# A change to a kernel

A Trainium2 kernel in raw Bass. Each change is traced through the code before it is run; then its result is given, and at the end why.

## The inputs

The reference program's inputs, by name, type and shape:

~~~text
L0_attn_hidden_states: float32 [4, 256, 512]
L0_attn_Wqkv: float32 [512, 544]
L0_attn_Wo: float32 [512, 512]
L0_ffn_qweight_gu: uint32 [64, 2752]
L0_ffn_qzeros_gu: uint32 [4, 344]
L0_ffn_scales_gu: float32 [4, 2752]
L0_ffn_g_idx_gu: int32 [512]
L0_ffn_qweight_down: uint32 [172, 512]
L0_ffn_qzeros_down: uint32 [10, 64]
L0_ffn_scales_down: float32 [10, 512]
L0_ffn_g_idx_down: int32 [1376]
~~~

## The kernel

This version passes the check below. Parts that the changes do not touch are left out, as marked.

~~~python
from contextlib import ExitStack
import numpy as np
import concourse.bass as bass
from concourse import mybir
F32 = mybir.dt.float32
F32R = mybir.dt.float32r
I32 = mybir.dt.int32
U8 = mybir.dt.uint8
BF16 = mybir.dt.bfloat16
ALU = mybir.AluOpType
ACT = mybir.ActivationFunctionType
AX_X = mybir.AxisListType.X
P = 128
EPS = 1e-5
STEP = 32
def alibi_slopes(n):
    cp2 = 2 ** int(np.floor(np.log2(n)))
    base = 2.0 ** (-2.0 ** (-(np.log2(cp2) - 3)))
    return [float(np.float32(v)) for v in base ** np.arange(1, n + 1, dtype=np.float64)]
class Steps:
    def __init__(self, eng, sem, base=0):
        self.eng, self.sem, self.base, self.n = eng, sem, base, 0
    def did(self, ins):
        ins.then_inc(self.sem, 1)
        self.n += 1
    def wait(self):
        self.eng.wait_ge(self.sem, self.base + self.n)
def macaron_block(nc, x_in, w_qkv, w_o, qw_gu, qz_gu, sc_gu, gi_gu, qw_d, qz_d, sc_d, gi_d, out):
    B, S, D = x_in.shape
    T = B * S
    HD = (w_qkv.shape[1] - D) // 2
    NH = D // HD
    F = qw_d.shape[0] * 8
    G_GU, G_D = sc_gu.shape[0], sc_d.shape[0]
    TT = T // P
    KT = D // P
    NJ = (F + P - 1) // P
    HALF = 4 * P
    NHALF = T // HALF
    SEC = (0, 3, 7, NJ)
    SECW = (SEC[1] * P, (SEC[2] - SEC[1]) * P, F - SEC[2] * P)
# ... lines 42 to 47 stand in the diff
    assert (D, HD, S, TT % 4, NHALF) == (512, 16, 2 * P, 0, 2)
    def jw(j):
        return min(P, F - j * P)
    x_tiles = x_in.rearrange("b (t p) d -> (b t) p d", p=P)
# ... lines 52 to 57 stand in the diff
              for n, w in enumerate(SECW)]
    q_rows = nc.dram_tensor("q_rows", (B, 2, P, KT * S), F32, kind="Internal").ap()
    slope_rows = nc.dram_tensor("slope_rows", (2, HD, NS * S), F32, kind="Internal").ap()
    d_rows = nc.dram_tensor("down_rows", (G_D, D + D // 4), F32, kind="Internal").ap()
    at = [(nc.sbuf_base + 255) // 256 * 256]
    def place(name, shape, dt, size):
        t = nc.alloc_sbuf_tensor_at(name, shape, dt, offset=at[0])
        n = int(np.prod(shape[1:])) * size
        at[0] += (n + 63) // 64 * 64
# ... lines 67 to 72 stand in the diff
    xn = place("xn", [P, 2, D], F32, 4)
    ident = place("ident", [P, P], F32, 4)
    above = place("above", [P, P], F32, 4)
    ident_b = place("ident_b", [P, P], BF16, 2)
    causal = place("causal", [P, P], BF16, 2)
    pid = place("pid", [P, 4], I32, 4)
    pmask = place("pmask", [P, 8], F32, 4)
    kmask = place("kmask", [P, 2], F32, 4)
    slope = place("slope", [P, 2, NS], F32, 4)
    slope_in = place("slope_in", [P, NS], F32, 4)
# ... lines 83 to 92 left out
    dq_at = at[0]
    raw = place("raw", [P, 3, 2 * P], I32, 4)
    raw_d = place("raw_d", [P, 2, D], I32, 4)
    wf = place("wf", [P, 2, D], F32, 4)
    zs = [place(f"zs{n}", [P, KT, 2, w], U8, 1) for n, w in enumerate(SECW)]
    at[0] = max(at[0], dq_at + 4 * (KT * (D + 9 * HD) + KT * D + KT * S))
    ff_at = at[0] = (at[0] + 255) // 256 * 256
# ... lines 100 to 102 left out
    tail_at = at[0]
# ... lines 104 to 106 left out
    top = at[0]
    at[0] = ff_at
    zw = place("zw", [64, WPR], I32, 4)
    zi = place("zi", [64, F], I32, 4)
    z8 = place("z8", [64, F], U8, 1)
    assert at[0] <= tail_at
    at[0] = dq_at
    wqkv = place("wqkv", [P, KT, D + 9 * HD], F32, 4)
    wo = place("wo", [P, KT, D], F32, 4)
    xa = place("xa", [P, KT, S], F32, 4)
    assert at[0] <= ff_at
    at[0] = ff_at
    pt_b = place("pt_b", [P, 4, 2, S], F32, 4)
    at_t = place("at_t", [P, 2, KT, S], F32, 4)
# ... lines 121 to 127 stand in the diff
    two = place("two", [P, 2, S], F32R, 4)
    far_at = tail_at + 2 * KT * 2 * SECW[1] * 4
    assert at[0] <= far_at
    at[0] = far_at
    qp_b = place("qp_b", [P, NS, S], F32R, 4)
    pt_a = place("pt_a", [P, 4, 2, S], F32, 4)
    pt_far = place("pt_far", [P, 4, 2, P], F32, 4)
# ... lines 135 to 140 stand in the diff
    pt = (pt_a, pt_b)
    assert top <= nc.sbuf_usable_end, (top, nc.sbuf_usable_end)
    ctx = ExitStack()
    with ctx:
        bank = [ctx.enter_context(nc.psum_tensor(f"bank{n}", [P, 512], F32)) for n in range(6)]
        wide = ctx.enter_context(nc.psum_tensor("bank6_7", [P, 1024], F32))
        bank += [wide[:, 0:512], wide[:, 512:1024]]
        acc = bank[0:4]
        gate_ps, up_ps = bank[4], bank[5]
        def sem(name):
            return ctx.enter_context(nc.semaphore(name))
# ... lines 152 to 166 left out
        s_ok = [sem(f"scale_rows_in_dram{n}") for n in range(3)]
        z_ok = [sem(f"zero_rows_in_dram{n}") for n in range(3)]
        d_rows_ok = sem("down_rows_in_dram")
        gathered = [sem(f"rows_gathered{n}") for n in range(3)]
        d_gathered = [sem(f"down_rows_gathered{j}") for j in range(NJ)]
        low4_ok = sem("nibble_mask_ready")
        gu_w = sem("gate_up_weight")
        gu_hi = sem("gate_up_hi_ready")
        gu_lo = sem("gate_up_lo_ready")
        d_w = sem("down_weight")
# ... lines 177 to 182 stand in the diff
        xt_hi = sem("xt_hi_ready")
        xt_lo = sem("xt_lo_ready")
        gate_ok = sem("gate_done")
        up_ok = sem("up_done")
        sil_ok = sem("silu_done")
        h_ok = sem("h_done")
        h_hi = sem("h_hi_ready")
        h_lo = sem("h_lo_ready")
        down_ok = sem("down_done")
        sum_ok = sem("token_tile_summed")
# ... lines 193 to 200 left out
        slopes_ok = sem("slope_table_ready")
        steps_ok = sem("key_steps_ready")
        slopes_wide = sem("slopes_widened")
        slopes_out = sem("slope_rows_in_dram")
        w_zeros = sem("k_weight_gaps_zeroed")
# ... lines 206 to 208 left out
        a_kp = sem("k_rows_ready")
# ... lines 210 to 212 left out
        a_qlo = sem("q_lo_ready")
        q_out = [sem(f"q_rows_in_dram{b}") for b in range(B)]
        q_in = [sem(f"q_rows_placed{b}") for b in range(B)]
        a_s = sem("scores_done")
        a_max = sem("max_ready")
# ... lines 218 to 220 left out
        m_in = [sem(f"max_rows_placed{b}") for b in range(B)]
        a_st = sem("shifted_scores_t_done")
        a_exp = sem("exp_done")
# ... lines 224 to 233 left out
        def tile_no(kind, s, t):
            return {"ffn": 4 * s + t + (8 if s >= 2 else 0), "attn": 8 + 2 * s + t}[kind]
        def jt(s, p):
            return ROWS1[p] if s == 1 else p
        def score_units(b, n):
            first = 2 + n if b == 1 else 4 * n // 3
            count = 1 + (n == 8) if b == 1 else 1 + (n % 3 == 2)
            return [] if b >= B or n > 8 else range(first, first + count)
        def ln_bank(b, t):
            return bank[6 + t] if b == 0 else (bank[7 - t] if b == 1 else bank[t])
        def kv_bank(b):
            return bank[6 + b] if b < 2 else bank[0]
        def q_bank(b, h):
            return bank[6 + h] if b == 0 else (bank[7 - h] if b == 1 else bank[1 - h])
        def out_bank(b, t):
            return bank[6 + t] if b == B - 1 else (bank[1 - t] if b == 0 else bank[t])
        def sums_bank(g):
            return bank[2 + g % 2]
        def normed(b):
            return xa if b == B - 1 else at_t[:, b % 2, :, :]
        def section(j):
            n = 0 if j < SEC[1] else (1 if j < SEC[2] else 2)
            return n, slice((j - SEC[n]) * P, (j - SEC[n]) * P + jw(j))
# ... lines 257 to 264 left out
        def d_weights(part, j):
            return w_d[0:jw(j), j, part, :]
        def tr_bank(s, t):
            return bank[t] if s == 0 else bank[6 + t % 2]
        @block.sync
        def _(sp):
            def load_raw(j):
                if j >= 3:
                    sp.wait_ge(gu_w, j - 2)
                for e in range(2):
                    src = bass.AP(qw_gu.tensor, j * P, [[2 * F, D // 8], [F, 2], [1, jw(j)]])
                    dst = raw[64 * e:64 * e + 64, j % 3, 0:2 * jw(j)].rearrange("p (g n) -> p g n", g=2)
                    sp.dma_start(dst, src).then_inc(raw_in[j % 3], 16)
            def load_raw_d(j):
                if j >= 2:
                    sp.wait_ge(d_w, j - 1)
                src = bass.AP(qw_d.tensor, j * (P // 8) * D, [[D, jw(j) // 8], [0, 8], [1, D]])
# ... lines 282 to 292 left out
            for n in (1, 2):
                cols = z8[0:2 * G_GU, SEC[n] * P:SEC[n] * P + SECW[n]].bitcast(F32)
                sp.dma_start(z_rows[n].rearrange("r (g n) -> (r g) n", g=2), cols).then_inc(z_ok[n], 16)
            sp.wait_ge(z_bytes[2], 1)
            sp.dma_start(d_rows[:, D:D + D // 4], z8[32:32 + G_D, 0:D].bitcast(F32)).then_inc(d_rows_ok, 16)
# ... lines 298 to 307 left out
            qkv_rows = w_qkv.rearrange("(k p) n -> p k n", p=P)
            sp.dma_start(wqkv[:, :, 0:D], qkv_rows[:, :, 0:D]).then_inc(aw_in, 16)
            sp.dma_start(wqkv[:, :, D + 8 * HD:D + 9 * HD], qkv_rows[:, :, D + HD:D + 2 * HD])\
                .then_inc(aw_in, 16)
            for c in (0, 2, 3, 4, 6, 7):
                cols = slice(D + c * HD, D + (c + 1) * HD)
                sp.dma_start(wqkv[:, :, cols], qkv_rows[:, :, D:D + HD]).then_inc(aw_in, 16)
            wo_rows = w_o.rearrange("(m o r) n -> m r o n", m=4, o=NO)
            for m in range(4):
                sp.dma_start(wo[32 * m:32 * m + 32, :, :], wo_rows[m]).then_inc(aw_in, 16)
# ... lines 318 to 323 stand in the diff
            for s in range(2):
                for r, part, rows in ((0, 64 * s, 1), (1, 64 * s + 32, 1), (2, 1, 2), (12, 12, 4)):
# ... lines 326 to 332 stand in the diff
                dst = qp[b][:, :, :].bitcast(F32).rearrange("p h q -> p (h q)")
                for s in range(2):
                    sp.dma_start(dst[64 * s + 16:64 * s + 32, :], slope_rows[s]).then_inc(q_in[b], 16)
            def q_to_dram(b, h):
                sp.wait_ge(a_qhi, 2 * b + h + 1)
                sp.wait_ge(a_qlo, 2 * b + h + 1)
                for part in range(2):
                    sp.dma_start(q_rows[b, part, :, 2 * h * S:2 * (h + 1) * S],
                                 qst[:, part, 2 * h:2 * h + 2, :].bitcast(F32).rearrange("p m q -> p (m q)"))\
                        .then_inc(q_out[b], 16)
            def q_to_rows(b, h):
                sp.wait_ge(q_out[b], 64 if b == 1 else 32 * (h + 1))
                dst = qp[b][:, :, :].bitcast(F32).rearrange("p (o m) q -> p o (m q)", o=NO)
                for s in range(2):
                    for row0, part in ((0, 0), (32, 1), (48, 0)):
                        src = bass.AP(q_rows.tensor, ((2 * b + part) * P + HD * s) * KT * S + 2 * h * S,
                                      [[KT * S, HD], [2 * HD * KT * S, NO], [1, 2 * S]])
                        rows = dst[64 * s + row0:64 * s + row0 + HD, :, 2 * h * S:2 * (h + 1) * S]
                        sp.dma_start(rows, src).then_inc(q_in[b], 16)
# ... lines 352 to 360 left out
            q_to_rows(1, 1)
            sp.wait_ge(up_ok, 2 * NJ)
            constant_rows(2)
            for h in range(2):
                q_to_dram(2, h)
                q_to_rows(2, h)
            sp.wait_ge(a_st, 2 * NU)
            constant_rows(3)
            for h in range(2):
# ... lines 370 to 375 stand in the diff
                n, cols = section(j)
# ... lines 377 to 382 stand in the diff
                sp.wait_ge(x_upd, TT + t + 1)
                sp.dma_start(out_tiles[t], x[:, t, :]).then_inc(stored, 16)
            sp.wait_ge(stored, 16 * TT)
        @block.gpsimd
        def _(pool):
            st = Steps(pool, pool_step)
            st.did(nc.gpsimd.iota(pid[:, 0:1], [[0, 1]], base=0, channel_multiplier=1))
            nc.gpsimd.memset(gidx[:, KT + NJ - 1:KT + NJ], 0).then_inc(gi_zeroed, 1)
            nc.gpsimd.memset(low4[:, :], 15).then_inc(low4_ok, 1)
# ... lines 392 to 396 left out
            nc.gpsimd.affine_select(out=ident[:, :], in_=ident[:, :], compare_op=ALU.not_equal, fill=1.0,
                                    base=0, pattern=[[-1, P]], channel_multiplier=1).then_inc(consts, 1)
            nc.gpsimd.affine_select(out=above[:, :], in_=above[:, :], compare_op=ALU.is_ge, fill=-1e30,
                                    base=0, pattern=[[-1, P]], channel_multiplier=1).then_inc(causal_f, 1)
            def groups(cols, count):
                g, neg = gidx[:, cols], gneg[:, cols]
                st.did(nc.gpsimd.tensor_scalar(neg, g, 0.0, float(count), ALU.is_lt, ALU.mult))
                st.wait()
                st.did(nc.gpsimd.tensor_tensor(g, neg, g, ALU.add))
# ... lines 406 to 415 left out
            def gather_down(j):
                row = bass.IndirectOffsetOnAxis(ap=gidx[0:jw(j), KT + j:KT + j + 1], axis=0)
                dst = w_d[0:jw(j), j, :, :].rearrange("p a n -> p (a n)")[:, 0:D + D // 4].bitcast(F32)
                nc.gpsimd.indirect_dma_start(dst, None, d_rows, row).then_inc(d_gathered[j], 16)
            pool.wait_ge(gi_sel, 2)
            groups(slice(0, KT), G_GU)
# ... lines 422 to 429 left out
            groups(slice(KT, KT + NJ), G_D)
# ... lines 431 to 443 left out
            pool.wait_ge(z_ok[2], 16)
            for kt in range(KT):
                gather_scales(2, kt)
                gather_zeros(2, kt)
            gather_down(3)
            for j in range(4, NJ):
                gather_down(j)
            pool.wait_ge(d_lo, NJ)
            pool.wait_ge(gu_lo, NJ)
# ... lines 453 to 469 stand in the diff
                                  allow_small_or_imprecise_dtypes=True))
            pool.wait_ge(masks_ok, 3)
            st.wait()
            far = vp[:, :, :, :, :].rearrange("p b t u d -> p (b t u d)")[:, 0:S]
            st.did(nc.gpsimd.tensor_scalar(far, kconst[:, :], kmask[:, 0:1], kmask[:, 1:2], ALU.is_ge, ALU.mult))
            st.did(nc.gpsimd.tensor_scalar(kconst[:, :], kconst[:, :], pmask[:, 2:3], pmask[:, 3:4], ALU.mult,
                                           ALU.add))
            st.wait()
            nc.gpsimd.tensor_tensor(kconst[:, :], kconst[:, :], far, ALU.add).then_inc(k_base, 1)
            pool.wait_ge(k_base, 1)
            nc.gpsimd.memset(vp[:, :, :, :, :], 1.0).then_inc(v_ones, 1)
            for b in range(B):
                for n in range(NU):
                    o, u = divmod(n, 3)
                    pool.wait_ge(a_exp, 2 * (NU * b + n) + 2)
# ... lines 485 to 488 left out
                    nc.gpsimd.affine_select(out=p, in_=p, compare_op=ALU.is_ge, fill=0.0, base=0,
# ... lines 490 to 492 left out
        def _(act):
# ... lines 494 to 501 left out
            scale_rows(0, slice(0, SECW[0]), slice(0, SECW[0]))
            act.dma_start(zw[32:32 + G_D, 0:D // 8], qz_d).then_inc(zd_in, 16)
# ... lines 504 to 511 left out
            scale_rows(1, slice(0, SECW[1]), slice(SEC[1] * P, SEC[2] * P))
            scale_rows(2, slice(0, SECW[2]), slice(SEC[2] * P, F))
            act.dma_start(d_rows[:, 0:D], sc_d).then_inc(d_rows_ok, 16)
# ... lines 515 to 535 left out
            def h_high(s, p):
                n = NJ * s + p
                act.wait_ge(h_ok, n + 1)
                if n >= 2:
                    act.wait_ge(down_ok, n - 1)
                nc.scalar.copy(hs[0:jw(jt(s, p)), n % 2, 0, :], hf[0:jw(jt(s, p)), n % 2, :]).then_inc(h_hi, 1)
            def x_copy(b, t):
                act.wait_ge(tr_ok, tile_no("attn", b, t) + 1)
                nc.scalar.copy(xa[:, :, t * P:(t + 1) * P],
                               ln_bank(b, t)[:, :].rearrange("p (k n) -> p k n", k=KT)).then_inc(a_xt, 1)
            def k_high(b):
                act.wait_ge(a_kv, b + 1)
# ... lines 548 to 554 stand in the diff
                if b >= 1 and h == 0:
                    act.wait_ge(q_out[b - 1], 64)
                src = q_bank(b, h)[:, :].rearrange("p (m q) -> p m q", m=2)
                nc.scalar.activation(qst[:, 0, 2 * h:2 * h + 2, :], src, ACT.Copy, scale=HD ** -0.5)\
# ... lines 559 to 565 stand in the diff
                act.wait_ge(a_mlo, b + 1)
                act.wait_ge(q_in[b], 16 * 14)
                for s in range(2):
                    for r in range(2):
                        act.dma_start(qp[b][64 * s + 18 + r:64 * s + 19 + r, :, :].bitcast(F32),
                                      two[s:NH:2, r, :].bitcast(F32)).then_inc(m_in[b], 16)
            def exps(b, n):
                o, u = divmod(n, 3)
                g, e = NO * b + o, NU * b + n
                if u < 2 and g >= 2:
# ... lines 576 to 578 left out
                for s in range(2):
                    act.wait_ge(a_st, 2 * e + s + 1)
                    dst = pt[o % 2][:, 2 * u:2 * u + 2, s, :] if u < 2 else pt_far[:, :, s, :]
                    src = bank[4 + s][:, :].rearrange("p (h q) -> p h q", h=2 if u < 2 else 4)
                    nc.scalar.activation(dst, src, ACT.Exp).then_inc(a_exp, 1)
            def even_heads(g):
# ... lines 585 to 587 left out
                for dst, m in ((num, 4), (den, 5)):
                    nc.scalar.activation(dst[:, :], sums_bank(g)[:, 0:S], ACT.Copy, scale=pmask[:, m:m + 1])\
# ... lines 590 to 595 left out
            nc.scalar.copy(z8[32:32 + G_D, 0:D], zi[32:32 + G_D, 0:D]).then_inc(z_bytes[2], 1)
# ... lines 597 to 636 left out
            def between(b, n):
# ... lines 638 to 646 left out
                if n == 9 and b + 1 < B:
                    max_high(b + 1)
                if n == 10 and b + 1 < B:
                    max_to_rows(b + 1)
                if b == B - 1 and n in (8, 10):
                    act.wait_ge(a_st, 2 * NU * (B - 1))
# ... lines 653 to 655 left out
            for b in range(B):
                for n in range(NU):
# ... lines 658 to 664 left out
            even_heads(NO * B - 1)
# ... lines 666 to 675 left out
        def _(dve):
# ... lines 677 to 683 left out
            def rstd_seed(half):
                a, u, y = nwt[:, 0, :], nwt[:, 1, :], rstd[:, 4 * half:4 * half + 4]
                st.wait()
                st.did(nc.vector.tensor_scalar(a, mv[:, 4 * half:4 * half + 4, 1], EPS, None, ALU.add))
# ... lines 688 to 691 left out
                st.did(nc.vector.tensor_scalar(y.bitcast(I32), u.bitcast(I32), -1.0, float(0x5f3759df),
                                               ALU.mult, ALU.add))
                st.did(nc.vector.tensor_scalar(a, a, -0.5, None, ALU.mult))
            def rstd_step(half):
                a, u, y = nwt[:, 0, :], nwt[:, 1, :], rstd[:, 4 * half:4 * half + 4]
                st.wait()
                st.did(nc.vector.tensor_tensor(u, y, y, ALU.mult))
                st.wait()
                st.did(nc.vector.tensor_tensor(u, u, a, ALU.mult))
                st.wait()
                st.did(nc.vector.scalar_tensor_tensor(out=y, in0=u, scalar=1.5, in1=y, op0=ALU.add,
                                                      op1=ALU.mult))
# ... lines 704 to 708 left out
            def xn_tile(n, tile, spread=False):
# ... lines 710 to 715 left out
                nc.vector.tensor_scalar(dst, src, mv[:, tile, 0:1],
                                        rstd[:, tile:tile + 1], ALU.subtract, ALU.mult).then_inc(xn_ok, 1)
# ... lines 718 to 725 left out
            def gu_weight(j):
# ... lines 727 to 740 left out
                nc.vector.tensor_tensor(w, w, gu_weights(0, j).bitcast(F32), ALU.mult).then_inc(gu_w, 1)
# ... lines 742 to 745 left out
            def d_weight(j):
# ... lines 747 to 754 left out
                st.did(nc.vector.scalar_tensor_tensor(out=w, in0=words, scalar=1.0,
                                                      in1=d_weights(1, j).bitcast(U8)[:, 0:D],
                                                      op0=ALU.subtract, op1=ALU.subtract))
                st.wait()
                nc.vector.tensor_tensor(w, w, d_weights(0, j).bitcast(F32), ALU.mult).then_inc(d_w, 1)
# ... lines 760 to 763 left out
            def h_mul(s, p):
# ... lines 765 to 769 left out
                nc.vector.tensor_tensor(hf[0:jw(jt(s, p)), n % 2, :], sil[0:jw(jt(s, p)), n % 2, :],
                                        up_ps[0:jw(jt(s, p)), :], ALU.mult).then_inc(h_ok, 1)
# ... lines 772 to 777 left out
            def ffn_out(s, tiles=range(4)):
                for t in tiles:
                    dve.wait_ge(*((sum_ok, 3 * s + t + 1) if t < 3 else (down_ok, NJ * (s + 1))))
                    r = x[:, 4 * (s % 2) + t, :]
                    nc.vector.scalar_tensor_tensor(out=r, in0=acc[t][:, :], scalar=0.5, in1=r,
                                                   op0=ALU.mult, op1=ALU.add).then_inc(x_upd, 1)
# ... lines 784 to 789 left out
            def unpack(n, rows, lo, hi):
                z = zi[rows, 8 * lo:8 * hi].rearrange("p (w e) -> p w e", e=8)
                for e in range(8):
                    nc.vector.tensor_scalar(z[:, :, e], zw[rows, lo:hi], 4 * e, 15,
# ... lines 794 to 796 left out
            unpack(0, slice(0, 2 * G_GU), 0, SECW[0] // 8)
# ... lines 798 to 800 left out
            for e in range(2):
                rows = slice(64 * e, 64 * e + 64)
                nc.vector.tensor_copy(gidx[rows, 0:KT], graw[rows, e:2 * KT:2]).then_inc(gi_sel, 1)
# ... lines 804 to 816 left out
            unpack(1, slice(0, 2 * G_GU), SECW[0] // 8, F // 8)
            dve.wait_ge(zd_in, 16)
            unpack(2, slice(32, 32 + G_D), 0, D // 8)
# ... lines 820 to 856 left out
            def partition_masks():
# ... lines 858 to 865 left out
                st.did(nc.vector.tensor_copy(pmask[:, 6:7], block))
                st.did(nc.vector.tensor_copy(pmask[:, 7:8], pair))
                st.did(nc.vector.tensor_copy(pmask[:, 5:6], pid[:, 3:4]))
                st.wait()
                for col, src, value in ((0, 6, 0.0), (1, 6, 3.0), (2, 7, 8.0), (3, 7, 9.0), (4, 5, 0.0)):
                    st.did(nc.vector.tensor_scalar(pmask[:, col:col + 1], pmask[:, src:src + 1], value, None,
                                                   ALU.is_equal))
                st.did(nc.vector.tensor_scalar(pmask[:, 6:7], pmask[:, 6:7], 2.0, None, ALU.is_equal))
                st.wait()
                st.did(nc.vector.tensor_tensor(pmask[:, 0:1], pmask[:, 0:1], pmask[:, 6:7], ALU.add))
                st.wait()
                nc.vector.tensor_tensor(pmask[:, 0:1], pmask[:, 0:1], pmask[:, 1:2], ALU.subtract)\
                    .then_inc(masks_ok, 1)
            def key_steps():
# ... lines 880 to 884 left out
                st.did(nc.vector.tensor_scalar(far, thr, 20.0, -1e30, ALU.is_ge, ALU.mult))
                st.did(nc.vector.tensor_scalar(pmask[:, 7:8], thr, 28.0, None, ALU.is_lt))
                st.wait()
                nc.vector.tensor_tensor(far, far, pmask[:, 7:8], ALU.mult).then_inc(masks_ok, 1)
                nc.vector.tensor_scalar(thr, thr, -19.0 - P / STEP, float(STEP), ALU.add, ALU.mult)\
                    .then_inc(masks_ok, 1)
            def slope_table():
                for s in range(2):
                    for h in range(NS):
                        a, m = divmod(h, 4)
                        ins = nc.vector.memset(slope[64 * s:64 * s + 64, 0, h:h + 1], SLOPES[8 * m + 2 * a + s])
                        ins.then_inc(slopes_set, 1)
# ... lines 897 to 906 left out
                    nc.vector.tensor_copy(slope_in[row0:row0 + 1, :], slope[row0:row0 + 1, 1, :])\
                        .then_inc(slopes_ok, 1)
            def tables():
                dve.wait_ge(consts, 1)
                dve.wait_ge(causal_f, 1)
                nc.vector.tensor_copy(ident_b[:, :], ident[:, :]).then_inc(tables_ok, 1)
                nc.vector.tensor_copy(causal[:, :], above[:, :]).then_inc(tables_ok, 1)
            def maxima(b, k):
                o, u = divmod(k, 3)
# ... lines 916 to 926 stand in the diff
                nc.vector.tensor_tensor(two[0:NH, 1, :], bank[6][0:NH, 0:S], two[0:NH, 0, :].bitcast(F32),
                                        ALU.subtract).then_inc(a_mlo, 1)
            def q_low(b, h):
                dve.wait_ge(a_qhi, 2 * b + h + 1)
                src = q_bank(b, h)[:, :].rearrange("p (m q) -> p m q", m=2)
                nc.vector.scalar_tensor_tensor(out=qst[:, 1, 2 * h:2 * h + 2, :], in0=src, scalar=HD ** -0.5,
                                               in1=qst[:, 0, 2 * h:2 * h + 2, :].bitcast(F32),
# ... lines 934 to 939 stand in the diff
                    dve.wait_ge(a_st, 2 * NU)
                    dve.wait_ge(a_pv, NO)
                if b == 2:
                    dve.wait_ge(slopes_out, 16 * 10)
                dve.wait_ge(a_khi, b + 1)
                rest = two[:, 1, :].bitcast(F32)
                src = kv_bank(b)
                st.did(nc.vector.scalar_tensor_tensor(out=rest, in0=src[:, 0:S], scalar=pmask[:, 1:2],
                                                      in1=kconst[:, :], op0=ALU.mult, op1=ALU.add))
                for u in range(2):
                    nc.vector.tensor_copy(vp[:, b % 3, :, u, u * HD:(u + 1) * HD],
# ... lines 951 to 959 stand in the diff
                    nc.vector.scalar_tensor_tensor(out=dst[:, :], in0=sums_bank(g)[:, S:2 * S],
                                                   scalar=pmask[:, m:m + 1], in1=dst[:, :],
                                                   op0=ALU.mult, op1=ALU.add).then_inc(a_odd, 1)
            def normalise(g):
                b, o = divmod(g, NO)
                dve.wait_ge(a_odd, 2 * g + 2)
                st.did(nc.vector.stream_shuffle(den[:, :], den[:, :], [(r + HD) % (2 * HD) for r in range(2 * HD)]))
                st.wait()
                st.did(nc.vector.reciprocal(den[:, :], den[:, :]))
# ... lines 969 to 971 left out
                nc.vector.tensor_tensor(normed(b)[:, o, :], num[:, :], den[:, :], ALU.mult).then_inc(a_norm, 1)
            def attn_out(b, t):
                dve.wait_ge(a_y, 2 * b + t + 1)
                r = x[:, 2 * b + t, :]
                nc.vector.tensor_tensor(r, r, out_bank(b, t)[:, :], ALU.add).then_inc(a_x, 1)
            for j in range(NJ):
                def units(slot):
                    k = 3 * (j - 6) + slot - 2
                    if 0 <= k < NU:
# ... lines 981 to 1015 left out
            def between(b, n):
# ... lines 1017 to 1039 left out
                if b >= 1 and n in ((6, 8) if b == B - 1 else (9, 11)):
                    attn_out(b - 1, int(n > 6 if b == B - 1 else n > 9))
                if b == B - 1:
# ... lines 1043 to 1059 left out
                if n == 9 and b + 1 < B:
                    max_low(b + 1)
            for b in range(B):
                for n in range(NU):
# ... lines 1064 to 1074 left out
            normalise(NO * B - 2)
            odd_heads(NO * B - 1)
            h_mul(2, 0)
            h_low(2, 0)
            normalise(NO * B - 1)
            h_mul(2, 1)
            h_low(2, 1)
            attn_out(B - 1, 0)
            attn_out(B - 1, 1)
# ... lines 1084 to 1103 left out
        def _(pe):
            def transposes(n, ps):
                pe.wait_ge(xn_ok, n + 1)
                for k in range(KT):
                    ins = nc.tensor.transpose(ps[:, k * P:(k + 1) * P], xn[:, n % 2, k * P:(k + 1) * P],
                                              ident[:, :])
                ins.then_inc(tr_ok, 1)
# ... lines 1111 to 1117 left out
            def gate_up(s, p, gu):
# ... lines 1119 to 1122 left out
                if s == 2 and j >= SEC[1] and gu == 0:
                    pe.wait_ge(refilled[j - SEC[1]], 16)
                if s == 2 and p == 0 and gu == 0:
                    pe.wait_ge(a_exp, 2 * NU * B)
                if n >= 1:
                    pe.wait_ge(*((sil_ok, n) if gu == 0 else (h_ok, n)))
                ps = (gate_ps, up_ps)[gu]
                for k in range(KT):
                    if s == 0 and gu == 0 and k == 0:
                        pe.wait_ge(gu_hi, j + 1)
                        pe.wait_ge(gu_lo, j + 1)
                    for q, (a, b) in enumerate(PARTS):
                        ins = nc.tensor.matmul(ps[0:jw(j), :], w_gu(a, k, gu, j), xt[:, b, k, :],
                                               start=(k == 0 and q == 0), stop=(k == KT - 1 and q == 2))
                ins.then_inc((gate_ok, up_ok)[gu], 1)
            def down(s, p):
# ... lines 1139 to 1144 stand in the diff
                if s in (1, 3) and p == 0:
                    pe.wait_ge(x_upd, 4 * s)
                if s == 2 and p == 0:
                    pe.wait_ge(a_norm, NO * B)
                    pe.wait_ge(xt_lo, 12)
                for t in range(4):
                    for q, (a, b) in enumerate(PARTS):
                        ins = nc.tensor.matmul(acc[t][:, :], hs[0:jw(j), n % 2, a, t * P:(t + 1) * P],
                                               w_d[0:jw(j), j, b, :],
                                               start=(p == 0 and q == 0), stop=(p == NJ - 1 and q == 2))
                    if p == NJ - 1 and t < 3:
                        ins.then_inc(sum_ok, 1)
                ins.then_inc(down_ok, 1)
            def project_kv(b):
                pe.wait_ge(a_xt, 2 * b + 2)
                pe.wait_ge(a_qlo, (1, 3, 6, 8)[b])
                ps = kv_bank(b)
                for k in range(KT):
                    nc.tensor.matmul(ps[:, 0:S], wqkv[:, k, D:D + 8 * HD], xa[:, k, :], start=(k == 0),
                                     stop=(k == KT - 1))
                for kt in range(2):
                    for k in range(KT):
                        ins = nc.tensor.matmul(ps[:, S + kt * HD:S + (kt + 1) * HD],
                                               xa[:, k, kt * P:(kt + 1) * P],
                                               wqkv[:, k, D + 8 * HD:D + 9 * HD],
                                               start=(k == 0), stop=(k == KT - 1))
                ins.then_inc(a_kv, 1)
            def project_q(b, h, steps=range(8)):
# ... lines 1173 to 1179 stand in the diff
                    ins = nc.tensor.matmul(q_bank(b, h)[:, m * S:(m + 1) * S],
                                           wqkv[:, k, (2 * h + m) * P:(2 * h + m + 1) * P], xa[:, k, :],
                                           start=(k == 0), stop=(k == KT - 1))
                if steps[-1] == 7:
                    ins.then_inc(a_q, 1)
            def scores(b, k):
# ... lines 1186 to 1218 stand in the diff
                    ins = nc.tensor.transpose(bank[6][0:NH, t * P:(t + 1) * P], nm[:, t, :], ident[:, :])
                ins.then_inc(a_mt, 1)
            def shifted_scores(b, n):
                o, u = divmod(n, 3)
# ... lines 1223 to 1239 stand in the diff
                b, o = divmod(g, NO)
                pe.wait_ge(a_sel, 3 * g + 2)
                if g == 0:
                    pe.wait_ge(x_upd, 8)
                if g >= 2:
                    pe.wait_ge(a_odd, 2 * g - 2)
                for u in range(2):
                    for i in range(4):
                        ins = nc.tensor.matmul(sums_bank(g)[32 * i:32 * i + 32, u * S:(u + 1) * S],
                                               vp[:, b % 3, 0, u, :], pt[o % 2][:, i, u, :],
                                               start=(u == 0), stop=False, skip_group_check=True)
                ins.then_inc(a_near, 1)
            def far_values(g):
                b, o = divmod(g, NO)
                pe.wait_ge(a_sel, 3 * g + 3)
                for u in range(2):
                    for i in range(4):
                        ins = nc.tensor.matmul(sums_bank(g)[32 * i:32 * i + 32, u * S + P:(u + 1) * S],
                                               vp[:, b % 3, 1, u, :], pt_far[:, i, u, :],
                                               start=False, stop=True, skip_group_check=True)
                ins.then_inc(a_pv, 1)
            def project_out(b, t, steps):
                pe.wait_ge(a_norm, NO * b + steps[-1] + 1)
                for k in steps:
                    ins = nc.tensor.matmul(out_bank(b, t)[:, :], normed(b)[:, k, t * P:(t + 1) * P],
                                           wo[:, k, :], start=(k == 0), stop=(k == KT - 1))
                if steps[-1] == KT - 1:
                    ins.then_inc(a_y, 1)
            def between(b, n):
                if (b, n) in ((0, 3), (0, 9)):
                    if n == 3:
# ... lines 1271 to 1277 stand in the diff
                if b == 0 and n in (4, 5, 6, 7):
                    h, half = divmod(n - 4, 2)
                    project_q(2, h, range(4 * half, 4 * half + 4))
                if (b, n) in ((0, 10), (0, 11), (1, 0), (1, 1)):
                    h, half = b, n % 2
                    project_q(3, h, range(4 * half, 4 * half + 4))
                if (b, n) in ((0, 8), (1, 2)):
                    project_kv(b + 2)
                if b >= 1:
                    quarters = (4, 4, 5, 5, 6, 6, 8, 8) if b == B - 1 else (5, 8, 9, 9, 10, 10, 11, 11)
                    for q, step in enumerate(quarters):
# ... lines 1289 to 1295 stand in the diff
                            project_out(b - 1, t, range(k, k + 1))
                if b == B - 1 and n in (7, 9):
                    for t in range(n - 7, n - 5):
                        ffn_transposes(2, t)
                if n == 9 and b + 1 < B:
                    max_transposes(b + 1)
            pe.wait_ge(consts, 1)
            for t in range(2):
                ffn_transposes(0, t)
            for t in range(2, 4):
# ... lines 1306 to 1317 left out
            for j in range(NJ):
                def unit(slot):
                    k = 3 * (j - 6) + slot - 2
                    if 0 <= k < NU:
# ... lines 1322 to 1327 left out
                if j == 3:
                    pe.wait_ge(aw_in, 16 * 12)
                    pe.wait_ge(w_zeros, 2)
                    project_q(0, 0)
                    project_q(0, 1)
                if j == 4:
                    project_kv(0)
                    pe.wait_ge(a_qlo, 2)
                    transposes(tile_no("attn", 1, 0), ln_bank(1, 0))
                if j == 5:
                    project_q(1, 0)
                if j == 6:
                    project_kv(1)
                unit(0)
                gate_up(1, j, 1)
                unit(1)
# ... lines 1344 to 1350 stand in the diff
                    project_q(1, 1)
                unit(2)
                if j == NJ - 1:
                    max_transposes(0)
            scores(1, 0)
            down(1, NJ - 1)
            scores(1, 1)
            for b in range(B):
                for n in range(NU):
                    shifted_scores(b, n)
# ... lines 1361 to 1370 left out
            near_values(NO * B - 1)
            gate_up(2, 0, 0)
            far_values(NO * B - 1)
# ... lines 1374 to 1377 left out
            project_out(B - 1, 0, range(KT))
            project_out(B - 1, 1, range(KT))
# ... lines 1380 to 1400 left out
def kernel(**inputs):
# ... lines 1402 to 1405 left out
    for name in _INS:
# ... lines 1407 to 1410 left out
        args.append(nc.dram_tensor(f"in_{name}", a.shape, mybir.dt.from_np(a.dtype), kind="ExternalInput").ap())
    shape = inputs["L0_attn_hidden_states"].shape
    out = nc.dram_tensor("out", shape, F32, kind="ExternalOutput").ap()
# ... lines 1414 to 1416 left out
~~~

## The check

Each version is built for the chip and then run in the instruction-level simulator with its race detector on. The run must end, and the outputs must be finite and agree with the reference within bounds. A version can fail by a data race, a semaphore race, a deadlock, NaN or inf, wrong values, a read of memory that it has not written, or a refusal by the build. The simulator fills memory that was never written with NaN and refuses most reads of bytes that still belong to an earlier tile.

## Change 1, to the kernel above

~~~diff
--- before.py
+++ after.py
@@ -42,6 +42,7 @@
     NO = NH // 8
     NU = 3 * NO
     NS = NH // 2
+    KP_J = SEC[1]
     ROWS1 = list(range(SEC[1], NJ)) + list(range(SEC[1]))
     SLOPES = alibi_slopes(NH)
     WPR = F // 8
@@ -52,6 +53,7 @@
     out_tiles = out.rearrange("b (t p) d -> (b t) p d", p=P)
     spill = [None] + [nc.dram_tensor(f"gate_up_part{n}", (P, 2 * KT * 2 * SECW[n]), F32, kind="Internal").ap()
                       for n in (1, 2)]
+    spill_d = nc.dram_tensor("down_part", (P, 2 * 2 * D), F32, kind="Internal").ap()
     s_rows = [nc.dram_tensor(f"scale_rows{n}", (G_GU, 2 * w), F32, kind="Internal").ap()
               for n, w in enumerate(SECW)]
     z_rows = [nc.dram_tensor(f"zero_rows{n}", (G_GU, 2 * w // 4), F32, kind="Internal").ap()
@@ -67,6 +69,7 @@
         return t
     x = place("x", [P, TT, D], F32, 4)
     w_near = place("w_near", [P, 2, KT, 2, SECW[0]], F32R, 4)
+    wd_at = at[0]
     w_d = place("w_d", [P, NJ, 2, D], F32R, 4)
     xt_at = at[0]
     xt = place("xt", [P, 2, KT, HALF], F32R, 4)
@@ -121,7 +124,7 @@
     assert at[0] <= tail_at
     qp_a = place("qp_a", [P, NS, S], F32R, 4)
     qst = place("qst", [P, 2, KT, S], F32R, 4)
-    kp = place("kp", [P, 3, S], F32R, 4)
+    steps = place("steps", [P, S], F32R, 4)
     kconst = place("kconst", [P, S], F32, 4)
     vp = place("vp", [P, 3, 2, 2, 2 * HD], F32, 4)
     nm = place("nm", [P, 2, NH], F32, 4)
@@ -135,6 +138,9 @@
     num = place("num", [P, S], F32, 4)
     den = place("den", [P, S], F32, 4)
     assert at[0] <= top, (at[0], top)
+    at[0] = wd_at + KP_J * 2 * D * 4
+    kp = place("kp", [P, 3, 2, S], F32R, 4)
+    assert at[0] <= wd_at + (KP_J + 2) * 2 * D * 4
     at[0] = xt_at
     qp_c = place("qp_c", [P, NS, S], F32R, 4)
     qp = (qp_a, qp_b, qp_c, qp_a)
@@ -177,6 +183,9 @@
         d_hi = sem("down_hi_ready")
         d_lo = sem("down_lo_ready")
         spilled = sem("tail_spilled")
+        d_spilled = sem("down_tiles_spilled")
+        d_refilled = sem("down_tiles_refilled")
+        k_gaps = sem("k_blocks_zeroed")
         refilled = [sem(f"tile{j}_refilled") for j in range(SEC[1], NJ)]
         xn_ok = sem("xn_ready")
         tr_ok = sem("xn_transposed")
@@ -318,6 +327,8 @@
             for n in (1, 2):
                 part = w_sec[n][:, :, :, :, :].bitcast(F32).rearrange("p a k g n -> p (a k g n)")
                 sp.dma_start(spill[n], part).then_inc(spilled, 16)
+            d_part = w_d[:, KP_J:KP_J + 2, :, :].bitcast(F32).rearrange("p j a n -> p (j a n)")
+            sp.dma_start(spill_d, d_part).then_inc(d_spilled, 16)
             sp.wait_ge(spilled, 32)
             sp.wait_ge(slopes_wide, 1)
             sp.wait_ge(steps_ok, 1)
@@ -326,7 +337,7 @@
                     sp.dma_start(slope_rows[s, r:r + rows], qp_a[part:part + rows, :, :].bitcast(F32)
                                  .rearrange("o h q -> o (h q)")).then_inc(slopes_out, 16)
                 sp.dma_start(slope_rows[s, 4:12].rearrange("r (h q) -> r h q", h=NS),
-                             kp[3:11, 2, :].bitcast(F32).unsqueeze(1).to_broadcast([8, NS, S]))\
+                             steps[3:11, :].bitcast(F32).unsqueeze(1).to_broadcast([8, NS, S]))\
                     .then_inc(slopes_out, 16)
             sp.wait_ge(slopes_out, 16 * 10)
             def constant_rows(b):
@@ -370,6 +381,7 @@
                 q_to_dram(3, h)
                 q_to_rows(3, h)
             sp.wait_ge(a_st, 2 * NU * B)
+            sp.dma_start(d_part, spill_d).then_inc(d_refilled, 16)
             sp.wait_ge(a_pv, NO * B)
             sp.wait_ge(a_norm, NO * B)
             for j in range(SEC[1], NJ):
@@ -377,6 +389,7 @@
                 whole = w_sec[n][:, :, :, :, :].bitcast(F32).rearrange("p a k g n -> p (a k g n)")
                 split = [v.rearrange("p (n c) -> p n c", c=SECW[n])[:, :, cols] for v in (whole, spill[n])]
                 sp.dma_start(*split).then_inc(refilled[j - SEC[1]], 16)
+            sp.wait_ge(d_refilled, 16)
             for done in refilled:
                 sp.wait_ge(done, 16)
             for t in range(TT):
@@ -453,17 +466,23 @@
             for c in (1, 5):
                 nc.gpsimd.memset(wqkv[:, :, D + c * HD:D + (c + 1) * HD], 0.0).then_inc(w_zeros, 1)
             pool.wait_ge(spilled, 32)
+            pool.wait_ge(d_spilled, 16)
+            pool.wait_ge(down_ok, NJ + 2)
+            pool.wait_ge(w_zeros, 2)
+            nc.gpsimd.memset(kp[64:128, :, 0, :].bitcast(F32), 0.0).then_inc(k_gaps, 1)
+            pool.wait_ge(k_gaps, 1)
+            nc.gpsimd.memset(kp[0:64, :, 1, :].bitcast(F32), 0.0).then_inc(k_gaps, 1)
             pool.wait_ge(up_ok, NJ + 4)
+            pool.wait_ge(k_gaps, 2)
             pool.wait_ge(slopes_ok, 4)
             nc.gpsimd.tensor_copy(qp_a[:, :, :],
                                   slope_in[:, :].unsqueeze(2).to_broadcast([P, NS, S])).then_inc(slopes_wide, 1)
-            steps = kp[:, 2, :]
             st.did(nc.gpsimd.memset(kconst[:, :], 1.0))
             st.wait()
             st.did(nc.gpsimd.affine_select(out=kconst[:, :], in_=kconst[:, :], compare_op=ALU.is_ge, fill=0.0,
                                            base=3 * STEP, pattern=[[1, S]], channel_multiplier=-STEP))
             st.wait()
-            nc.gpsimd.affine_select(out=steps, in_=kconst[:, :], compare_op=ALU.is_ge, fill=0.0, base=-2 * STEP - 1,
+            nc.gpsimd.affine_select(out=steps[:, :], in_=kconst[:, :], compare_op=ALU.is_ge, fill=0.0, base=-2 * STEP - 1,
                                     pattern=[[-1, S]], channel_multiplier=STEP).then_inc(steps_ok, 1)
             pool.wait_ge(steps_ok, 1)
             st.did(nc.gpsimd.iota(kconst[:, :], [[1, S]], base=-P, channel_multiplier=0,
@@ -548,7 +567,7 @@
                 if b >= 2:
                     act.wait_ge(m_in[b - 2], 64)
                 else:
-                    act.wait_ge(a_kp, b)
+                    act.wait_ge(a_kp, 2 * b)
                 nc.scalar.copy(two[:, 0, :], kv_bank(b)[:, 0:S]).then_inc(a_khi, 1)
             def q_high(b, h):
                 act.wait_ge(a_q, 2 * b + h + 1)
@@ -559,7 +578,7 @@
                     .then_inc(a_qhi, 1)
             def max_high(b):
                 act.wait_ge(a_mt, b + 1)
-                act.wait_ge(a_kp, min(b + 2, B))
+                act.wait_ge(a_kp, 2 * min(b + 2, B))
                 nc.scalar.copy(two[0:NH, 0, :], bank[6][0:NH, 0:S]).then_inc(a_mhi, 1)
             def max_to_rows(b):
                 act.wait_ge(a_mhi, b + 1)
@@ -916,11 +935,11 @@
                 e = NU * b + k
                 if k == 0 and b >= 1:
                     dve.wait_ge(a_mt, b)
-                h0, heads = (4 * o, 4) if u == 0 else (4 * o + 2 * u - 2, 2)
-                for s in range(2):
-                    dve.wait_ge(a_s, 2 * e + s + 1)
-                    nc.vector.tensor_reduce(nm[:, min(u, 1), 2 * h0 + s:2 * (h0 + heads) + s - 1:2],
-                                            bank[6 + s][:, :].rearrange("p (h n) -> p h n", h=heads),
+                for i in range(2):
+                    h0, rows = (4 * o + 2 * i, 4) if u == 0 else (4 * o + 2 * u - 2 + i, 2)
+                    dve.wait_ge(a_s, 2 * e + i + 1)
+                    nc.vector.tensor_reduce(nm[:, min(u, 1), 2 * h0:2 * h0 + rows],
+                                            bank[6 + i][:, :].rearrange("p (h n) -> p h n", h=rows),
                                             AX_X, ALU.max, negate=True).then_inc(a_max, 1)
             def max_low(b):
                 dve.wait_ge(a_mhi, b + 1)
@@ -934,6 +953,7 @@
                                                op0=ALU.mult, op1=ALU.subtract).then_inc(a_qlo, 1)
             def k_low(b):
                 if b == 0:
+                    dve.wait_ge(k_gaps, 2)
                     dve.wait_ge(k_base, 1)
                     dve.wait_ge(v_ones, 1)
                 if b == 3:
@@ -951,9 +971,11 @@
                                           src[:, S:S + 2 * HD].rearrange("p (t d) -> p t d", t=2))\
                         .then_inc(a_vp, 1)
                 st.wait()
-                nc.vector.scalar_tensor_tensor(out=kp[:, b % 3, :], in0=two[:, 0, :].bitcast(F32),
-                                               scalar=pmask[:, 0:1], in1=rest, op0=ALU.mult, op1=ALU.add)\
-                    .then_inc(a_kp, 1)
+                for u in range(2):
+                    rows = slice(64 * u, 64 * u + 64)
+                    nc.vector.scalar_tensor_tensor(out=kp[rows, b % 3, u, :], in0=two[rows, 0, :].bitcast(F32),
+                                                   scalar=pmask[rows, 0:1], in1=rest[rows, :],
+                                                   op0=ALU.mult, op1=ALU.add).then_inc(a_kp, 1)
             def odd_heads(g):
                 dve.wait_ge(a_even, 2 * g + 2)
                 for dst, m in ((num, 5), (den, 4)):
@@ -1139,6 +1161,8 @@
                 n, j = NJ * s + p, jt(s, p)
                 pe.wait_ge(h_hi, n + 1)
                 pe.wait_ge(h_lo, n + 1)
+                if s == 2 and j == KP_J:
+                    pe.wait_ge(d_refilled, 16)
                 if s == 0:
                     pe.wait_ge(d_hi, j + 1)
                     pe.wait_ge(d_lo, j + 1)
@@ -1173,7 +1197,7 @@
                 if steps[0] == 0:
                     pe.wait_ge(a_xt, 2 * b + 2)
                     if h == 1 and b == 1:
-                        pe.wait_ge(a_kp, b)
+                        pe.wait_ge(a_kp, 2 * b)
                         pe.wait_ge(a_vp, 2 * b)
                 for n in steps:
                     m, k = divmod(n, KT)
@@ -1186,33 +1210,28 @@
                 o, u = divmod(k, 3)
                 if k == 0:
                     pe.wait_ge(q_in[b], 16 * 14)
-                    pe.wait_ge(a_kp, b + 1)
+                    pe.wait_ge(a_kp, 2 * b + 2)
                     if b == 0:
                         pe.wait_ge(tables_ok, 2)
                         pe.wait_ge(a_qlo, 4)
-                        pe.wait_ge(a_kp, 2)
+                        pe.wait_ge(a_kp, 4)
                         pe.wait_ge(a_vp, 4)
                     else:
                         pe.wait_ge(a_mlo, b)
-                else:
-                    pe.wait_ge(a_max, 2 * (NU * b + k))
-                heads = 4 if u == 0 else 2
-                for s in range(2):
-                    ps = bank[6 + s][:, :].rearrange("p (h n) -> p h n", h=heads)
-                    nc.tensor.matmul(ps[:, :, 4 * P // heads - P:], ident_b[:, :],
-                                     causal[:, :].unsqueeze(1).to_broadcast([P, heads, P]),
+                rows, keys, tile = (4, P, 0) if u == 0 else (2, S, 1)
+                for i in range(2):
+                    if k >= 1:
+                        pe.wait_ge(a_max, 2 * (NU * b + k - 1) + i + 1)
+                    ps = bank[6 + i][:, :].rearrange("p (r n) -> p r n", r=rows)
+                    nc.tensor.matmul(ps[:, :, keys - P:], ident_b[:, :],
+                                     causal[:, :].unsqueeze(1).to_broadcast([P, rows, P]),
                                      start=True, stop=False, skip_group_check=True)
-                for i in range(heads):
-                    for s in range(2):
-                        rows = slice(64 * s, 64 * s + 64)
-                        w = 4 * P // heads
-                        h = 4 * o + i if u == 0 else 4 * o + 2 * u - 2 + i
-                        ins = nc.tensor.matmul(bank[6 + s][:, i * w:(i + 1) * w],
-                                               qp[b][rows, h, min(u, 1) * P:(min(u, 1) + 1) * P],
-                                               kp[rows, b % 3, 0:w], start=False, stop=(i == heads - 1),
+                    for r in range(0, rows, 2):
+                        h = 4 * o + 2 * i + r // 2 if u == 0 else 4 * o + 2 * u - 2 + i
+                        ins = nc.tensor.matmul(ps[:, r:r + 2, :], qp[b][:, h, tile * P:(tile + 1) * P],
+                                               kp[:, b % 3, :, 0:keys], start=False, stop=(r == rows - 2),
                                                skip_group_check=True)
-                        if i == heads - 1:
-                            ins.then_inc(a_s, 1)
+                    ins.then_inc(a_s, 1)
             def max_transposes(b):
                 pe.wait_ge(a_max, 2 * NU * (b + 1))
                 for t in range(2):
@@ -1223,17 +1242,16 @@
                 e = NU * b + n
                 if n == 0:
                     pe.wait_ge(m_in[b], 64)
-                if e >= 1:
-                    pe.wait_ge(a_exp, 2 * e)
-                else:
+                if e == 0:
                     pe.wait_ge(h_ok, 2 * NJ)
                 heads = 2 if u < 2 else 4
                 for s in range(2):
-                    rows = slice(64 * s, 64 * s + 64)
+                    if e >= 1:
+                        pe.wait_ge(a_exp, 2 * e - 1 + s)
                     if u < 2:
-                        w, q = kp[rows, b % 3, 0:P], qp[b][rows, 4 * o + 2 * u:4 * o + 2 * u + 2, :]
+                        w, q = kp[:, b % 3, s, 0:P], qp[b][:, 4 * o + 2 * u:4 * o + 2 * u + 2, :]
                     else:
-                        w, q = kp[rows, b % 3, P:S], qp[b][rows, 4 * o:4 * o + 4, P:S]
+                        w, q = kp[:, b % 3, s, P:S], qp[b][:, 4 * o:4 * o + 4, P:S]
                     nc.tensor.matmul(bank[4 + s][:, :].rearrange("p (h q) -> p h q", h=heads), w, q, start=True, stop=True)\
                         .then_inc(a_st, 1)
             def near_values(g):
@@ -1271,7 +1289,7 @@
                         pe.wait_ge(x_upd, 8)
                     else:
                         pe.wait_ge(a_qlo, 6)
-                        pe.wait_ge(a_kp, 3)
+                        pe.wait_ge(a_kp, 6)
                         pe.wait_ge(a_vp, 6)
                     for t in range(2):
                         transposes(tile_no("attn", 2 + (n == 9), t), ln_bank(2, t))
@@ -1289,7 +1307,7 @@
                         if step == n:
                             t, k = divmod(q, 4)
                             if k == 0 and b == 1:
-                                pe.wait_ge(*((a_kp, 4) if t else (a_qlo, 7)))
+                                pe.wait_ge(*((a_kp, 8) if t else (a_qlo, 7)))
                                 pe.wait_ge(a_vp, 8 * t)
                             if k == 0 and b >= 2:
                                 pe.wait_ge(a_x, 2 * b - 2)
@@ -1344,7 +1362,7 @@
                 if j >= 1:
                     down(1, j - 1)
                 if j == 4:
-                    pe.wait_ge(a_kp, 1)
+                    pe.wait_ge(a_kp, 2)
                     pe.wait_ge(a_vp, 2)
                     transposes(tile_no("attn", 1, 1), ln_bank(1, 1))
                 if j == 5:
~~~

### Trace

1. The diff, in order.
 - `KP_J = SEC[1]` = 3. `spill_d` is a new DRAM buffer (P, 2·2·D). `wd_at` is the byte offset of `w_d`.
 - `kp` leaves the tail area. `steps` [P,S] takes its place, so `kconst`, `vp`, `nm` and `two` shift down. The new `kp` [P,3,2,S] lies over `w_d` tiles 3 and 4.
 - New semaphores: `d_spilled`, `d_refilled`, `k_gaps`.
 - Sync: spill of `d_part`, slope rows from `steps`, refill after the last `a_st`, final wait.
 - Pool: two memsets of `kp`; `steps` becomes the tile.
 - Act: `a_kp` thresholds doubled.
 - DVE: `maxima` goes by bank index i; `k_low` writes two halves.
 - PE: `down` waits for `d_refilled`; `scores` and `shifted_scores` contract over 128 rows; `a_kp` thresholds doubled.

2. Space. `kp` takes 3·2·256·4 = 6144 bytes. Two `w_d` tiles hold 2·(2·512·4) = 8192. `wd_at + 3·4096` is tile 3's start, so the assert holds. `at[0]` is then reset to `xt_at`, so nothing follows `kp`. The old tail `kp` was 3072 bytes and `steps` is 1024, so `assert at[0] <= far_at` only gets easier. The shifted tiles stay between `tail_at` and `far_at`, the same section that spill 1 copies out, so their guards cover the same bytes as before.

3. Name check. The `steps` parameters of `project_q` and `project_out` shadow the tile only inside those functions. Pool's local assignment `steps = kp[:, 2, :]` is gone, so Pool reads the outer tile. Sync reads `steps[3:11, :]` after `steps_ok`, which the full `affine_select` increments. Closed.

4. Is `w_d` complete when `d_part` is read? The waits before the spill stand in lines left out. Sync has by then issued `wqkv` loads over the `dq_at` area that holds `wf` and `raw_d`, and those loads themselves require the dequantisation to be finished. Pool, for its own write there, waits `d_lo, NJ`. Nothing printed shows the spill to be early. Tiles 3 and 4 have 128 rows each. The DRAM shape 2·2·512 = 2048 per row matches, F32 to F32, with no cast on this queue.

5. Could Pool's memset hit `w_d` tiles still in use? `ROWS1` starts 3, 4, so stage 1 uses tile 3 at p=0 and tile 4 at p=1. `down_ok` is NJ after stage 0 and NJ+2 after p=1. Pool waits `down_ok, NJ + 2` and `d_spilled, 16`. PE's later stage-1 products use tiles 5 and up, then 0 to 2. The writes follow every earlier reader.

6. Do those waits close a cycle? `down(1, 1)` is issued at loop j=2. Pool's next wait, `up_ok, NJ + 4`, needs `gate_up(1, 3, 1)` at j=3, which comes later anyway. PE at j=3 waits `w_zeros, 2`, issued by Pool before the new waits. The `d_part` DMA stands before Sync's wait on `slopes_wide`. DVE's `k_low(0)` waits `k_gaps, 2`, reached in Pool before `k_base`, which `k_low(0)` also waits for. No cycle.

7. Who writes each byte of `kp`? The memsets fill rows 64–127 of block 0 and rows 0–63 of block 1 in all three slots. `k_low(b)` writes rows 0–63 of block 0 and rows 64–127 of block 1 in slot b%3. Together they cover the slot. DVE waits `k_gaps, 2`, which carries the spill and `down` order across. The memsets are on partitions 0 and 64 through a float32 view; Pool works on SBUF only. Does writing zeros as F32 into an F32R tile trouble the matmul? Zero has the same bits in either form, and the passing code fills `qp` by `.bitcast(F32)` DMAs; the Trainium skill does not say whether the builder examines a memset. This remains a small risk.

8. `k_low` operands. `two[rows]`, `rest[rows]`, `pmask[rows]` and `kp[rows]` all start at partition 0, or all at 64. The Trainium skill's VectorE page warns of two SBUF inputs starting in different quadrants; here they agree. `st.wait()` stands between writing `rest` and reading it.

9. Slot reuse: b=3 writes slot 0, last read by batch 0's `shifted_scores`. `dve.wait_ge(a_st, 2 * NU)` covers that, and the zero blocks are untouched.

10. `a_kp` is now 2 per batch. `k_high(1)` waits 2. `max_high(0)` waits 4, and `max_high(2)` waits 8. `project_q(1,1)` waits 2; `scores(0,0)` waits 4, `scores(3,0)` 8; batch 2's transposes 6; `project_out` 8; j=4 waits 2. Each is the end of the same `k_low` as before. One engine makes the increments in order. Any further wait in left-out lines cannot be checked.

11. `scores`, u=0: rows=4, keys=128. Bank 6+i gets the mask over all 512 columns with start, then r=0 and r=2. Output `ps[:, r:r+2, :]` is [128,2,128], as is the right operand. Head is 4o+2i+r/2; block 0 gives s=0 and block 1 gives s=1, because the other 64 rows of that block are zero. For u=1 or 2: rows=2, keys=256, one product of 512 columns, head 4o+2u-2+i. The mask writes columns 128–255 and 384–511; the start clears the whole bank's bits, so the product overwrites the rest and adds there, as the skill's PSUM page gives it. The stop falls on r=rows-2. One bank each, 512 fp32.

12. Does the 128-row contraction meet unwritten or non-finite `qp` rows? Both 64-row halves were already read, in full, by the old pair of products, and `q_in, 16 * 14` covers both. Zero times finite is zero.

13. `maxima`, u=0, i=1, o=0: h0=2, rows=4, columns 4–7, matching (head 2,s0),(2,s1),(3,s0),(3,s1). For u=2, i=1: h0=3, columns 6–7. Column 2h+s as before, with all 32 heads covered.

14. Bank reuse: at unit k, bank 6+i waits `a_max` ≥ 2(e−1)+i+1, exactly the i-th reduction of the preceding unit. At k=0 with b≥1, `max_transposes` has already waited for all of batch b−1, and `a_mlo` frees bank 6.

15. `shifted_scores`: bank 4+s waits `a_exp` ≥ 2e−1+s, the s-th exp of unit e−1. At e=1: 1 then 2. Operands: `kp[:, slot, s, 0:P]` is 128×128, moving operand 2·256 or 4·128 = 512. The zero half removes the other head. `m_in, 64` covers both halves' maximum rows.

16. Refill. Sync waits `a_st, 2 * NU * B` = every last read of `kp`, since matmuls complete in program order; earlier `scores` come before that. `spill_d` was complete: `d_spilled` → Pool → `k_gaps` → DVE → PE → `a_st`. `down(2,3)` waits `d_refilled, 16`; tile 4 and stage 3 come later on PE. The refill needs no `down` of stage 2, so no cycle.

17. Weighing. No printed line gives a race, a wrong threshold or an unwritten byte. The riskiest access is the Pool memset over live `w_d` tiles, closed by `pool.wait_ge(down_ok, NJ + 2)` with `pool.wait_ge(d_spilled, 16)`; its counterpart is `pe.wait_ge(d_refilled, 16)`. The remaining doubts are the F32 memset under an F32R matmul and left-out `a_kp` waits. The forecast is a pass.

Verdict before the run: it passes the check (chance of passing: 77 in 100).

### Result

The version passed the check. It also gave the right result on a Trainium2 chip.

## Why change 1 passed

A near version failed with a data race:

~~~text
RaceCondition: Serialization hazard (Pool instruction with Q7 core 0 writing SBUF partitions 64-79 then Pool instruction with Q7 core 4 writing SBUF partitions 64-79): the earlier instruction is Pool instruction #58 and engine Pool is only synchronized with Pool instructions through #57 when the current instruction issues; two Q7 cores both reading, or both writing, the same 16 SBUF partitions at the same time can corrupt data and hang the Pool engine (seen on trn2 hardware). Make the Pool engine wait for the earlier instruction's completion before it issues the current one.
Earlier instruction:
[cut]
~~~

From that version to this one:

~~~diff
--- before.py
+++ after.py
@@ -467,10 +467,12 @@
                 nc.gpsimd.memset(wqkv[:, :, D + c * HD:D + (c + 1) * HD], 0.0).then_inc(w_zeros, 1)
             pool.wait_ge(spilled, 32)
-            pool.wait_ge(up_ok, NJ + 4)
             pool.wait_ge(d_spilled, 16)
             pool.wait_ge(down_ok, NJ + 2)
-            for u in range(2):
-                gap = kp[64 - 64 * u:128 - 64 * u, :, u, :]
-                nc.gpsimd.memset(gap.bitcast(F32), 0.0).then_inc(k_gaps, 1)
+            pool.wait_ge(w_zeros, 2)
+            nc.gpsimd.memset(kp[64:128, :, 0, :].bitcast(F32), 0.0).then_inc(k_gaps, 1)
+            pool.wait_ge(k_gaps, 1)
+            nc.gpsimd.memset(kp[0:64, :, 1, :].bitcast(F32), 0.0).then_inc(k_gaps, 1)
+            pool.wait_ge(up_ok, NJ + 4)
+            pool.wait_ge(k_gaps, 2)
             pool.wait_ge(slopes_ok, 4)
             nc.gpsimd.tensor_copy(qp_a[:, :, :],
~~~

The near version broke in Pool's own order. Pool's cores are counted from the operand's start partition, and the message's rule, real on trn2, is that two cores must not write the same 16 partitions without a completion wait between them. The memset of `kp[64:128, :, 0, :]` starts at 64, so core 0 writes 64-79. The `wqkv` memsets before it and the `tensor_copy` into `qp_a` after it start at 0, so there core 4 writes 64-79.

The version orders both sides: `pool.wait_ge(w_zeros, 2)` before, `pool.wait_ge(k_gaps, 1)` after, and `pool.wait_ge(k_gaps, 2)` before the copy.

In the near version Pool had no wait on `k_gaps`. #58 with core 0 on 64-79 fits its first gap memset. The later instruction's text is cut; it is likely the `qp_a` copy, since the second gap covers only 0-63 and needs no core 4.

There `up_ok, NJ + 4` came before the memsets, and PE waits `w_zeros, 2` before that fourth stage-1 product, which fits "through #57". With `up_ok` moved later, `down_ok, NJ + 2` ends before that PE wait, so in the printed lines only the explicit `w_zeros` wait orders the `wqkv` memsets before the gap memsets. Leaving it out was not run.

The trace in hindsight. The forecast was right. Steps 5, 6, 7 and 16 close the overlay of `kp` on `w_d`: last readers, cycle, written bytes and refill. The real near miss was never tested: step 7 sets down "partitions 0 and 64" without asking which Q7 core writes 64-79 in the neighbouring Pool instructions, and step 6 cites `w_zeros, 2` only as a cycle question. Step 10 has one false clause: the wait `a_kp, 6` stands in the `else` branch, taken at `(0, 9)`, where `tile_no("attn", 2 + (n == 9), t)` names batch 3's transposes, not batch 2's; the threshold itself is right. Step 6 calls `up_ok, NJ + 4` Pool's next wait, but after `down_ok, NJ + 2` the waits on Pool's own `w_zeros, 2` and `k_gaps, 1` come first; its finding of no cycle stands. The result settles the doubt over an F32 memset under an F32R matmul, and the chip run was right too. Step 4 rested partly on waits in left-out lines, and step 10 left unseen `a_kp` waits open; the pass shows no failure there.

To carry over. When a change adds a Pool instruction whose operand starts at a partition other than 0, count cores from that start and check for a Pool wait on completion or an explicit drain between it and each neighbouring Pool instruction with which it both reads, or both writes, the same 16 partitions through another core, even in a different buffer.
